# A change to a kernel

A Trainium2 kernel in raw Bass. Each change is traced through the code before it is run; then its result is given, and at the end why.

## The kernel

This version passes the check below. Parts that the changes do not touch are left out, as marked.

~~~python
from contextlib import ExitStack
import numpy as np
import concourse.bass as bass
from concourse import mybir
F32 = mybir.dt.float32
F32R = mybir.dt.float32r
BF16 = mybir.dt.bfloat16
I32 = mybir.dt.int32
U32 = mybir.dt.uint32
ALU = mybir.AluOpType
ACT = mybir.ActivationFunctionType
AX_X = mybir.AxisListType.X
P = 128
D = 128
B, S, SC = 16, 256, 64
T = B * S // P
UPS = S // P
XH, XD = 16, 8
XP = XH // 2
HALF = D // 2
LH, LD, WIN = 8, 64, 64
LP = LH // 2
INNER = LH * LD
# ... lines 24 to 50 left out
def constants():
# ... lines 52 to 55 left out
    tri = np.zeros((P, P), f)
# ... lines 57 to 59 left out
    causal = np.zeros((P, SC), f)
# ... lines 61 to 77 left out
def after(eng, sem, count):
    if count > 0:
        eng.wait_ge(sem, count)
def settle(eng, totals):
    for sem, count in totals:
        eng.wait_ge(sem, count)
class Shared:
    def __init__(self, nc, a, out, ctx):
        self.nc, self.a, self.out, self.ctx = nc, a, out, ctx
        def sb(name, cols, dt=F32, rows=P):
            return ctx.enter_context(nc.sbuf_tensor(name, [rows, cols], dt))
        self.x, self.y = sb("x", T * D), sb("y", T * D)
        self.c32 = sb("c32", a["c32"].shape[1])
        self.c16 = sb("c16", a["c16"].shape[1], BF16)
# ... lines 92 to 94 left out
        self.own = c32[:, o:o + XH // 2]
        o += XH // 2
        self.halves = c32[:, o:o + 2]
        o += 2
        self.iota = c32[:, o:o + E]
        o += E
        self.cos_t, self.sin_t = c32[:, o:o + nt], c32[:, o + nt:o + 2 * nt]
        o += 2 * nt
        self.tri, self.causal = c32[:, o:o + P], c32[:, o + P:o + P + SC]
        self.ident16 = c16[:, 0:P]
        self.lmask = c16[:, P:].rearrange("p (u n) -> p u n", u=UPS)
        self.small = sb("small", 64)
# ... lines 107 to 113 stand in the diff
        self.kT = [sb(f"kT{l}", 2 * B * SC, F32R) for l in range(2)]
# ... lines 115 to 120 stand in the diff
        self.mw1, self.mw2 = sb("mw1", 2 * HID), sb("mw2", 3 * D)
        self.vec = sb("vec", 8)
        self.ones_row = sb("ones_row", P, F32, 1)
        self.w1, self.w2, self.rw = sb("w1", CH * P), sb("w2", CH * D), sb("rw", E)
        self.s_aw, self.s_mw, self.s_ew = (ctx.enter_context(nc.semaphore(i)) for i in ("aw", "mw", "ew"))
        self.n_aw, self.n_mw = 16 * 8, 16 * 13
    def sem(self, name):
        return self.ctx.enter_context(self.nc.semaphore(name))
def tok(t, n):
    return t[:, D * n:D * n + D]
def col(v):
    return v.rearrange("(p o) -> p o", o=1)
def load_twice(eng, dst, src, signal):
    for e in range(2):
        eng.dma_start(dst.rearrange("p (i e c) -> p i e c", i=2, e=2)[:, :, e, :], src.rearrange("p (i c) -> p i c", i=2))\
            .then_inc(signal, 16)
def load_bias_twice(eng, dst, src, signal):
    for e in range(2):
        for i in range(2):
            eng.dma_start(dst[HALF * e:HALF * e + HALF, i:i + 1], col(src[HALF * i:HALF * i + HALF])).then_inc(signal, 16)
class Phase:
    def __init__(self, g, name):
        self.g, self.name = g, name
        self.mem, self.taken = ExitStack(), [{}, {}]
    def sb(self, label, cols, dt=F32, rows=P):
        return self.mem.enter_context(self.g.nc.sbuf_tensor(f"{self.name}_{label}", [rows, cols], dt))
    def many(self, label, n, cols, dt=F32):
        return [self.sb(f"{label}{i}", cols, dt) for i in range(n)]
    def bank(self, label, at, n=1):
# ... lines 150 to 153 left out
    def take(self, pe, l, label):
        for sem, count in self.taken[l][label]:
            pe.wait_ge(sem, count)
    def close(self):
        self.mem.close()
def load_attention_weights(sp, g, l):
# ... lines 160 to 163 left out
    for i, name in enumerate(("L0_ffn_q_scale", "L0_ffn_k_scale")):
        v = a[name][l]
        sp.dma_start(g.scl[:, LD * i:LD * i + LD], v.partition_broadcast(P)).then_inc(g.s_aw, 16)
        lo = 2 * LD + LD * i
        sp.dma_start(g.scl[:, lo:lo + LD // 2], v[LD // 2:LD].partition_broadcast(P)).then_inc(g.s_aw, 16)
        sp.dma_start(g.scl[:, lo + LD // 2:lo + LD], v[0:LD // 2].partition_broadcast(P)).then_inc(g.s_aw, 16)
def load_mlp_weights(sp, g, l):
    a, bias = g.a, g.a["L0_ffn_b1"][l]
    sp.dma_start(g.mw1[:, :], a["L0_ffn_w1"][l]).then_inc(g.s_mw, 16)
    sp.dma_start(g.vec[:, 0:1], col(a["L0_ffn_ln_g"][l])).then_inc(g.s_mw, 16)
    sp.dma_start(g.vec[:, 1:2], col(a["L0_ffn_ln_b"][l])).then_inc(g.s_mw, 16)
    for c, k in enumerate(HCH):
        sp.dma_start(g.mw2[0:k, D * c:D * c + D], a["L0_ffn_w2"][l][P * c:P * c + k, :]).then_inc(g.s_mw, 16)
        sp.dma_start(g.vec[0:k, 2 + c:3 + c], col(bias[P * c:P * c + k])).then_inc(g.s_mw, 16)
        sp.dma_start(g.vec[0:k, 5 + c:6 + c], col(bias[HID + P * c:HID + P * c + k])).then_inc(g.s_mw, 16)
# ... lines 179 to 185 left out
class Norm:
    def __init__(self, g, name):
        self.g = g
        self.s_st, self.s_rs, self.s_nm = (g.sem(f"{name}_{i}") for i in ("stats", "rstd", "norm"))
    def stats(self, v, k, t, src):
        after(v, self.s_nm, k - 1)
        v.bn_stats(t[:, 0:6], src).then_inc(self.s_st, 1)
        v.wait_ge(self.s_st, 2 * k + 1)
        v.bn_aggr(t[:, 6:8], t[:, 0:6]).then_inc(self.s_st, 1)
    def rstd(self, g, k, t):
        g.wait_ge(self.s_st, 2 * k + 2)
        after(g, self.s_nm, k - 1)
        g.tensor_scalar(t[:, 8:9], t[:, 7:8], 1e-5, None, ALU.add).then_inc(self.s_rs, 1)
        g.wait_ge(self.s_rs, 2 * k + 1)
        g.tensor_tensor(t[:, 9:10], t[:, 8:9], self.g.neg_half, ALU.pow).then_inc(self.s_rs, 1)
    def norm(self, v, k, t, dst, src):
        v.wait_ge(self.s_rs, 2 * k + 2)
        v.tensor_scalar(dst, src, t[:, 6:7], t[:, 9:10], ALU.subtract, ALU.mult).then_inc(self.s_nm, 1)
class Setup(Phase):
# ... lines 205 to 232 stand in the diff
                     self.g.a["x"].rearrange("b (u p) d -> p (b u) d", p=P)[:, lo:hi, :]).then_inc(self.s_x[i], 16)
    def sync(self, sp, l, s):
        g, a = self.g, self.g.a
        if s == -3:
            o = P + XH // 2 + 2 + E
            o2 = o + 2 * UPS * 2 * LD
# ... lines 239 to 260 stand in the diff
            load_bias_twice(sp, g.bq, a["L1_xattn_bq"], self.s_bq)
# ... lines 262 to 284 stand in the diff
                self.product_k(pe, 0, i)
# ... lines 286 to 344 stand in the diff
        v.tensor_tensor(g.vall[0][:, 512 * q:512 * q + 512].rearrange("p (b d) -> p b d", d=D),
                        self.ps_v0[q].rearrange("p (b d) -> p b d", d=D),
                        self.maskw[:, 4 * q:4 * q + 4].unsqueeze(2).broadcast_to([P, 4, D]), ALU.mult).then_inc(self.s_ve, 1)
    def vector(self, v, l, s):
        g = self.g
        if s == -3:
            v.wait_ge(self.s_mc, 32)
            v.tensor_scalar(g.maskc[:, :], self.maskci[:, :], 0.0, None, ALU.not_equal).then_inc(self.s_md, 1)
# ... lines 353 to 360 stand in the diff
            v.wait_ge(self.s_md, 4)
# ... lines 362 to 378 stand in the diff
            for t, value in ((g.ones_row[:, :], 1.0), (g.neg_half, -0.5), (g.one, 1.0)):
                p.memset(t, value).then_inc(self.s_clear, 1)
# ... lines 381 to 389 stand in the diff
LAG = 8
class Cross(Phase):
    def __init__(self, g):
        super().__init__(g, "x")
        self.s_z, self.s_h, self.s_hc, self.s_q, self.s_qc, self.s_kb, self.s_pr, self.s_cr, self.s_qr, self.s_vb, self.s_s, \
            self.s_e, self.s_t, self.s_tc, self.s_o, self.s_oc, self.s_w, self.s_up, self.s_sm, self.s_ot, self.s_on, \
            self.s_nt, self.s_nc, self.s_ln, self.s_ly, self.s_rs, self.s_hn, self.s_yn = (g.sem(f"x_{i}") for i in (
                "z", "h", "hc", "q", "qc", "kb", "pr", "cr", "qr", "vb", "s", "e", "t", "tc", "o", "oc", "w", "up", "sm",
                "ot", "on", "nt", "nc", "ln", "ly", "rs", "hn", "yn"))
        self.khl, self.khm = self.many("khl", 2, XH * SC, F32R), self.many("khm", 2, XH * SC, F32R)
        self.qhh, self.qlm = self.many("qhh", 2, 2 * P, F32R), self.many("qlm", 2, 2 * P, F32R)
        self.h, self.hT = self.many("h", 2, D), self.many("hT", 2, D)
        self.vpair = self.many("vpair", 2, XP * 32)
        self.e, self.eT = self.many("e", 2, XH * SC), self.many("eT", 2, XH * SC)
        self.od = self.many("od", 2, 2 * P)
        self.on, self.onT = self.many("on", 2, D), self.many("onT", 2, D)
        self.st, self.stat = self.many("st", 4, 32), self.many("stat", 2, 2 * XH)
        self.banks = []
        for l, (s, t, x, q, o, w) in enumerate(((0, 2, 4, 5, 6, 7), (4, 2, 6, 7, 0, 1))):
            self.banks.append([self.bank(f"ps_s{l}", s, 2), self.bank(f"ps_t{l}", t, 2), self.bank(f"ps_x{l}", x),
                               self.bank(f"ps_q{l}", q), self.bank(f"ps_o{l}", o), self.bank(f"ps_w{l}", w)])
    def rooted(self, l, n):
        return 3 * ((T + LAG) * l + n + 1)
# ... lines 413 to 416 left out
    def tensor(self, pe, l, s):
        g = self.g
        ps_s, ps_t, ps_x, ps_q, ps_o, ps_w = self.banks[l]
        n = s - 3
        if 0 <= n < T:
# ... lines 422 to 426 left out
            pe.wait_ge(self.s_cr, 4 * (l + 1))
# ... lines 428 to 430 left out
            rows = HALF + 1 if l or n % 2 else P
            for i in range(2):
                dst, at, half = ps_s[:, 512 * i:512 * i + 512], slice(512 * i, 512 * i + 512), slice(P * i, P * i + P)
# ... lines 434 to 437 left out
        if 0 <= n < T:
# ... lines 439 to 442 left out
            if n == 0:
                self.take(pe, l, "q")
                pe.wait_ge(self.setup.s_wq[l], 32)
# ... lines 446 to 449 left out
        if 0 <= n < T:
# ... lines 451 to 455 left out
            pe.transpose(ps_w[:, P:2 * P], self.on[n % 2][:, :], g.ident).then_inc(self.s_nt, 1)
# ... lines 457 to 487 left out
        if 0 <= n < T:
            k = T * l + n
            pe.wait_ge(self.s_nc, k + 1)
            if n == 0:
                pe.wait_ge(self.setup.s_wo[l], 16 * (l + 1))
            m = pe.matmul(ps_w[:, 0:D], self.onT[n % 2][:, :], g.wo[l][:, :], start=True, stop=not l)
            if l:
                m = pe.matmul(ps_w[:, 0:D], g.ones_row[:, :], g.bfc[:, :], start=False, stop=True)
            m.then_inc(self.s_w, 1)
        n = s - 1
        if 0 <= n < T:
            k = T * l + n
            pe.wait_ge(self.s_hn, k + 1)
            after(pe, self.s_hc, k)
            if n == 0:
                self.take(pe, l, "x")
                pe.wait_ge(self.setup.s_id, 16)
            pe.transpose(ps_x[:, 0:P], self.h[n % 2][:, :], g.ident).then_inc(self.s_h, 1)
# ... lines 506 to 511 stand in the diff
            act.wait_ge(self.s_rs, self.rooted(l, n))
            after(act, self.s_h, k - 1)
            act.activation(self.h[n % 2][:, :], tok(g.x, n), ACT.Identity, bias=t[:, 20:21], scale=t[:, 18:19]).then_inc(self.s_hn, 1)
        m = n - LAG
        if not l and 0 <= m < T:
            t = self.st[n % 4]
            act.wait_ge(self.s_rs, self.rooted(0, n))
            act.activation(tok(g.y, m), tok(g.x, m), ACT.Identity, bias=t[:, 21:22], scale=t[:, 19:20]).then_inc(self.s_yn, 1)
        n = s - 5
        if 0 <= n < T:
# ... lines 522 to 524 left out
            act.activation(self.eT[n % 2][:, :], ps_t[:, :], ACT.Copy).then_inc(self.s_tc, 1)
        n = s - 2
        if 0 <= n < T:
# ... lines 528 to 530 left out
            act.activation(self.hT[n % 2][:, :], ps_x[:, 0:P], ACT.Copy).then_inc(self.s_hc, 1)
        n = s - 1
        if 0 <= n < T and n % 2 == 0:
            k, b = T * l + n, n // 2
            act.wait_ge(self.s_cr, 4 * (l + 1))
            act.wait_ge(self.setup.s_mk, 1 + l)
            after(act, self.s_s, k - 2)
            act.activation(self.khm[b % 2][HALF:HALF + 1, :].rearrange("p (h k) -> p h k", k=SC),
                           g.padrow[l][HALF:HALF + 1, SC * b:SC * b + SC].unsqueeze(1).broadcast_to([1, XH, SC]), ACT.Copy)\
# ... lines 540 to 545 left out
        if 0 <= n < T:
            k = T * l + n
            act.wait_ge(self.s_q, k + 1)
            if l and n == 0:
                act.wait_ge(self.setup.s_bq, 64)
            after(act, self.s_s, k - 1)
            for i in range(2 if l else 1):
                at = slice(P * i, P * i + P) if l else slice(0, 2 * P)
                q = act.activation(self.qhh[n % 2][:, at], ps_q[:, at], ACT.Identity, bias=g.bq[:, i:i + 1] if l else 0.0)
            q.then_inc(self.s_qc, 1)
        n = s - 6
        if 0 <= n < T:
# ... lines 558 to 564 stand in the diff
            act.wait_ge(self.s_o, k + 1)
            after(act, self.s_ot, k - 1)
            act.activation(self.od[n % 2][:, :], ps_o[:, 0:2 * P], ACT.Copy).then_inc(self.s_oc, 1)
# ... lines 568 to 581 stand in the diff
            v.wait_ge(self.s_sm, 2 * k + 1)
            after(v, self.s_t, k - 1)
            v.tensor_tensor(self.e[n % 2][:, :].rearrange("p (h k) -> p h k", k=SC), ps_s[:, :].rearrange("p (h k) -> p h k", k=SC),
                            self.stat[n % 2][:, 0:XH].unsqueeze(2).broadcast_to([P, XH, SC]), ALU.add).then_inc(self.s_sm, 1)
        n = s - 6
        o4 = ps_o[:, 256:512].rearrange("p (r c) -> p r c", c=32)
        inv = self.stat[n % 2][:, XH:2 * XH].rearrange("p (r e) -> p r e", e=2)
        if 0 <= n < T:
# ... lines 590 to 592 left out
        if 0 <= s - 7 < T:
            m = s - 7
            v.wait_ge(self.s_w, T * l + m + 1)
            if m == 0:
                v.wait_ge(self.setup.s_tanh, 1)
            v.scalar_tensor_tensor(out=tok(g.x, m), in0=ps_w[:, 0:D], scalar=g.tg[:, l:l + 1], in1=tok(g.x, m),
                                   op0=ALU.mult, op1=ALU.add).then_inc(self.s_up, 1)
        if 0 <= n < T:
# ... lines 601 to 603 left out
            v.tensor_tensor(self.on[n % 2][:, :].rearrange("p (r e d) -> p r e d", e=2, d=XD),
                            o4[:, :, 0:16].rearrange("p r (e d) -> p r e d", e=2),
                            inv.unsqueeze(3).broadcast_to([P, XP, 2, XD]), ALU.mult).then_inc(self.s_on, 1)
        n = s
        if 0 <= n < T:
# ... lines 609 to 611 left out
            elif n in self.setup.x_parts:
                v.wait_ge(self.setup.s_x[self.setup.x_parts.index(n)], 16)
# ... lines 614 to 632 left out
        if 0 <= n < T:
# ... lines 634 to 637 left out
            if l:
                for i in range(2):
                    at = slice(P * i, P * i + P)
# ... lines 641 to 645 left out
    def roots(self, p, l, n):
        t, lo, hi = self.st[n % 4], 0 if n < T else 1, 2 if not l and n >= LAG else 1
# ... lines 648 to 652 left out
        if hi == 2:
            p.wait_ge(self.s_ly, 2 * (n - LAG) + 2)
            after(p, self.s_yn, n - LAG - 3)
        p.tensor_scalar(t[:, 16 + lo:16 + hi], both[:, lo:hi, 1], 1e-5, None, ALU.add).then_inc(self.s_rs, 1)
# ... lines 657 to 663 left out
    def gpsimd(self, p, l, s):
        g = self.g
        if s == -3:
# ... lines 667 to 669 left out
            if l:
                for t in self.vpair:
                    p.tensor_copy(t[:, :].rearrange("p (r c) -> p r c", c=32)[:, :, 16:18],
                                  g.halves.unsqueeze(1).broadcast_to([P, XP, 2])).then_inc(self.s_z, 1)
                p.wait_ge(self.s_z, 6)
        n = s - 1
        if 0 <= n < (T if l else T + LAG):
            self.roots(p, l, n)
        n = s - 3
        if 0 <= n < T and n % 2 == 0:
# ... lines 680 to 682 left out
            if n == 0:
                p.wait_ge(self.setup.s_id, 16)
            p.wait_ge(self.setup.s_v1 if l else self.setup.s_ve, min((b + 1) // 4 + 1, 4))
            for i in range(2):
                if i:
                    p.wait_ge(self.s_vb, base + 1)
                src = tok(g.vall[l], b if i else (b + 1) % B)[SC * i:SC * i + SC, :].rearrange("p (r e d) -> p r e d", e=2, d=XD)[:, :, i, :]
                dst = self.vpair[b % 2][SC * i:SC * i + SC, :].rearrange("p (r c) -> p r c", c=32)
                p.tensor_copy(dst[:, :, XD * i:XD * i + XD], src).then_inc(self.s_vb, 1)
            p.wait_ge(self.s_vb, base + 2)
            if not l:
                p.tensor_tensor(self.vpair[b % 2][:, :].rearrange("p (r c) -> p r c", c=32)[:, :, 16:18],
                                g.halves.unsqueeze(1).broadcast_to([P, XP, 2]),
                                g.maskc[:, b:b + 1].unsqueeze(2).broadcast_to([P, XP, 2]), ALU.mult).then_inc(self.s_vb, 1)
# ... lines 697 to 708 stand in the diff
                                    src[:, i, :].unsqueeze(1).broadcast_to([rows, XH // 2, SC]),
                                    g.own[0:rows, :].unsqueeze(2).broadcast_to([rows, XH // 2, SC]), ALU.mult)
            m.then_inc(self.s_kb, 1)
            p.wait_ge(self.s_kb, k + 1)
def load_shifted(sp, h, s_d, src, n, k):
    r = n % UNROLL
    sp.dma_start(h[r][:, 0:64], src[:, D * n:D * n + 64]).then_inc(s_d[r], 16)
    sp.dma_start(h[r][1:P, 64:D], src[0:P - 1, D * n + 64:D * n + D]).then_inc(s_d[r], 16)
    if n % 2:
        sp.dma_start(h[r][0:1, 64:D], src[P - 1:P, D * n - 64:D * n]).then_inc(s_d[r], 16)
def landed(k):
    return (48 if k % 2 else 32) * (k // UNROLL + 1)
class Local(Phase):
    def __init__(self, g):
        super().__init__(g, "a")
        self.mem = g.ctx
        self.s_tab, self.s_z, self.s_h, self.s_hc, self.s_vc, self.s_t, self.s_kc, self.s_s, self.s_en, self.s_et, self.s_o, \
            self.s_oc, self.s_y, self.s_yc, self.s_qk, self.s_v, self.s_sq, self.s_r, self.s_ss, self.s_n, self.s_hr, \
            self.s_wh, self.s_wr, self.s_nq, self.s_qc, self.s_mx, self.s_e, self.s_ec = (g.sem(f"a_{i}") for i in (
                "tab", "z", "h", "hc", "vc", "t", "kc", "s", "en", "et", "o", "oc", "y", "yc", "qk", "v", "sq", "r", "ss", "n",
                "hr", "wh", "wr", "nq", "qc", "mx", "e", "ec"))
        self.s_d, self.s_vx = [g.sem(f"a_d{i}") for i in range(UNROLL)], [g.sem(f"a_vx{i}") for i in range(2)]
        nt = UPS * 2 * LD
        self.rtab = self.sb("rtab", 2 * nt)
        self.h = self.many("h", UNROLL, D)
        self.hT, self.hTr = self.many("hT", UNROLL, D, F32R), self.many("hTr", UNROLL, D, F32R)
        self.wqh, self.wqr = self.sb("wqh", 3 * INNER, F32R), self.sb("wqr", 3 * INNER, F32R)
# ... lines 736 to 749 left out
    def sync(self, sp, l, s):
# ... lines 751 to 753 left out
        if 0 <= n < T:
# ... lines 755 to 757 left out
            else:
                sp.wait_ge(self.cross.s_yn, n + 1)
# ... lines 760 to 772 left out
    def scores(self, pe, ps_s, pair, e, x, u, b):
        rows, at = slice(LD * e, LD * e + LD), P * (LP * e + pair)
# ... lines 775 to 784 left out
    def tensor(self, pe, l, s):
        g = self.g
        ps_qk, ps_t, ps_a, ps_b, ps_s = self.banks[l]
# ... lines 788 to 794 left out
        if 0 <= n < T:
# ... lines 796 to 800 left out
            self.project_h(pe, ps_b[:, :], n, 1024).then_inc(self.s_v, 1)
# ... lines 802 to 852 left out
        if 0 <= n < T:
# ... lines 854 to 860 left out
            pe.transpose(ps_a[:, 0:P], self.h[n % UNROLL][:, :], g.ident).then_inc(self.s_h, 1)
        n = s - 6
        if 0 <= n < T:
# ... lines 864 to 869 left out
            for pair in range(LP):
                for x in range(2):
                    vv = self.vx[b % 2] if 2 * u + x == 2 else self.vt[n % UNROLL]
                    for e in range(2):
                        at = P * (LP * e + pair) + WIN * x
# ... lines 875 to 893 left out
    def scalar(self, act, l, s):
        g = self.g
        ps_qk, ps_t, ps_a, ps_b, ps_s = self.banks[l]
        if s == -3:
# ... lines 898 to 900 left out
            act.activation(self.wqh[:, :], g.wqkv[:, :], ACT.Copy).then_inc(self.s_wh, 1)
        n = s - 4
        if 0 <= n < T:
            k, u, b = T * l + n, n % 2, n // 2
            rows = slice(0, WIN) if u else slice(WIN, P)
            act.wait_ge(self.s_v, k + 1)
            after(act, self.s_o, k - 2)
            act.activation(self.vx[b % 2][rows, :], ps_b[rows, :], ACT.Copy).then_inc(self.s_vx[u], 1)
            act.activation(self.vt[n % UNROLL][:, :], ps_b[:, :], ACT.Copy).then_inc(self.s_vc, 1)
# ... lines 910 to 916 left out
        if 0 <= n < T:
# ... lines 918 to 920 left out
            act.activation(self.kTr[b % 2][:, :].rearrange("p (r t) -> p r t", t=S)[:, :, P * u:P * u + P],
                           ps_t[:, 512:1024].rearrange("p (r t) -> p r t", t=P), ACT.Copy).then_inc(self.s_kc, 1)
        n = s
        if 0 <= n < T:
# ... lines 925 to 927 left out
            act.activation(self.hT[n % UNROLL][:, :], ps_a[:, 0:P], ACT.Copy).then_inc(self.s_hc, 1)
# ... lines 929 to 945 left out
        if 0 <= n < T:
# ... lines 947 to 949 left out
            act.activation(self.eT[n % 2][:, :], ps_t[:, :], ACT.Copy).then_inc(self.s_ec, 1)
    def rotate(self, v, ps_qk, n, k, i):
        nt, at, u = UPS * 2 * LD, slice(INNER * i, INNER * i + INNER), n % 2
        qk, out1, out2 = (t[:, at].rearrange("p (h d) -> p h d", d=LD) for t in (ps_qk, self.rot[u], self.rot2))
        lo = 2 * LD * u + LD * i
        cos_, sin_ = self.rtab[:, lo:lo + LD], self.rtab[:, nt + lo:nt + lo + LD]
        v.tensor_tensor(out1, qk, cos_.unsqueeze(1).broadcast_to([P, LH, LD]), ALU.mult).then_inc(self.s_r, 1)
# ... lines 957 to 960 left out
    def vector(self, v, l, s):
        g = self.g
        ps_qk, ps_t, ps_a, ps_b, ps_s = self.banks[l]
        nt = UPS * 2 * LD
        if s == -3:
# ... lines 966 to 968 left out
            for u in range(UPS):
                for i, src in enumerate((g.cos_t, g.sin_t)):
                    w = 2 * LD
                    v.tensor_tensor(self.rtab[:, nt * i + w * u:nt * i + w * u + w], src[:, w * u:w * u + w],
                                    g.scl[:, w * i:w * i + w], ALU.mult).then_inc(self.s_tab, 1)
            v.wait_ge(self.s_tab, 4 * (l + 1))
        if s == -2:
            v.wait_ge(self.s_wh, l + 1)
            v.tensor_tensor(self.wqr[:, :], g.wqkv[:, :], self.wqh[:, :], ALU.subtract).then_inc(self.s_wr, 1)
# ... lines 978 to 983 left out
        if 0 <= n < T:
            v.wait_ge(self.s_y, T * l + n + 1)
            v.tensor_tensor(tok(g.y, n), ps_a[:, 0:D], tok(g.y, n), ALU.add).then_inc(self.s_yc, 1)
# ... lines 987 to 994 left out
        if 0 <= n < T:
# ... lines 996 to 1002 left out
            v.tensor_tensor(stat[:, 24:32].rearrange("p (e r) -> p e r", e=2), stat[:, 0:8].rearrange("p (e r) -> p e r", e=2),
                            stat[:, 48:56].rearrange("p (r e) -> p e r", e=2), ALU.mult).then_inc(self.s_mx, 1)
# ... lines 1005 to 1018 left out
        if 0 <= n < T:
# ... lines 1020 to 1022 left out
            v.tensor_copy(self.oT[n % 2][:, :], ps_b[:, :]).then_inc(self.s_oc, 1)
        n = s
        if 0 <= n < T:
# ... lines 1026 to 1028 left out
            v.tensor_tensor(self.hTr[r][:, :], ps_a[:, 0:P], self.hT[r][:, :], ALU.subtract).then_inc(self.s_hr, 1)
# ... lines 1030 to 1037 left out
        if 0 <= n < T:
            k, r = T * l + n, self.rot[n % 2][:, 0:INNER]
            v.wait_ge(self.s_r, 4 * k + 2)
            v.tensor_tensor(r, r, self.rot2[:, 0:INNER], ALU.add).then_inc(self.s_nq, 1)
# ... lines 1042 to 1045 left out
    def gpsimd(self, p, l, s):
# ... lines 1047 to 1059 left out
        if 0 <= n < T:
# ... lines 1061 to 1066 left out
            p.tensor_tensor(t[:, 48:64], t[:, 32:48], g.neg_half.broadcast_to([P, 16]), ALU.pow).then_inc(self.s_n, 1)
            p.wait_ge(self.s_r, 4 * k + 4)
            p.tensor_tensor(r, r, self.rot2[:, INNER:], ALU.add).then_inc(self.s_n, 1)
        n = s - 2
        if 0 <= n < T:
# ... lines 1072 to 1074 left out
            p.tensor_tensor(r, r, t[:, 56:64].unsqueeze(2).broadcast_to([P, LH, LD]), ALU.mult).then_inc(self.s_n, 1)
class Mlp(Phase):
    def __init__(self, g):
        super().__init__(g, "f")
        self.mem = g.ctx
        self.s_z, self.s_t, self.s_hc, self.s_g, self.s_a, self.s_y, self.s_yc, self.s_gl, self.s_ac, self.s_up = (
            g.sem(f"f_{i}") for i in ("z", "t", "hc", "g", "a", "y", "yc", "gl", "ac", "up"))
        self.s_d = [g.sem(f"f_d{i}") for i in range(UNROLL)]
# ... lines 1083 to 1104 left out
    def tensor(self, pe, l, s):
        g = self.g
        ps_x, ps_g, ps_a, ps_y = self.banks[l]
# ... lines 1108 to 1130 left out
        if 0 <= n < T:
# ... lines 1132 to 1139 left out
            m.then_inc(self.s_g, 1)
# ... lines 1141 to 1147 left out
    def scalar(self, act, l, s):
        g = self.g
        ps_x, ps_g, ps_a, ps_y = self.banks[l]
# ... lines 1151 to 1161 left out
        if 0 <= n < T:
            k, u = T * l + n, n % 2
            act.wait_ge(self.s_g, k + 1)
            after(act, self.s_ac, 3 * (k - 1))
            for c, w in enumerate(HCH):
                act.activation(self.gl[u][0:w, P * c:P * c + P], ps_g[u][0:w, P * c:P * c + P], ACT.Gelu,
                               bias=g.vec[0:w, 5 + c:6 + c]).then_inc(self.s_gl, 1)
    def vector(self, v, l, s):
        g = self.g
        ps_x, ps_g, ps_a, ps_y = self.banks[l]
# ... lines 1172 to 1175 left out
        if 0 <= n < T:
# ... lines 1177 to 1180 left out
            for c, w in enumerate(HCH):
                at = slice(P * c, P * c + P)
                v.scalar_tensor_tensor(out=self.act[u][0:w, at], in0=ps_a[u][0:w, at], scalar=g.vec[0:w, 2 + c:3 + c],
                                       in1=self.gl[u][0:w, at], op0=ALU.add, op1=ALU.mult).then_inc(self.s_ac, 1)
# ... lines 1185 to 1189 left out
        if l and 0 <= n < T:
            v.wait_ge(self.s_yc, T + n + 1)
            v.scalar_tensor_tensor(out=tok(g.x, n), in0=self.yo[n % 2][:, :], scalar=g.tg[:, 2:3], in1=tok(g.x, n),
                                   op0=ALU.mult, op1=ALU.add).then_inc(self.s_up, 1)
        n = s - 8
        if 0 <= n < T:
# ... lines 1196 to 1199 left out
            v.tensor_tensor(dst, ps_y[n % 2][:, 0:D], tok(g.y, n), ALU.add).then_inc(self.s_yc, 1)
# ... lines 1201 to 1216 left out
class Experts(Phase):
    def __init__(self, g):
        super().__init__(g, "m")
        self.s_t, self.s_hc, self.s_r, self.s_p, self.s_y, self.s_up, self.s_h, self.s_re, self.s_sq, self.s_top, self.s_comb, \
            self.s_yw, self.s_out = (g.sem(f"m_{i}") for i in (
# ... lines 1222 to 1275 left out
    def scalar(self, act, l, s):
        n = s - 2
        if 0 <= n < T:
# ... lines 1279 to 1281 left out
            act.activation(self.hT[n % 2][:, :], self.ps_x[:, 0:P], ACT.Copy).then_inc(self.s_hc, 1)
# ... lines 1283 to 1296 left out
    def vector(self, v, l, s):
# ... lines 1298 to 1301 left out
        if later:
            v.wait_ge(self.s_comb, 4 * n + 4)
            v.wait_ge(self.s_y, n + 1)
            v.tensor_tensor(self.yw[n % 2][:, :].rearrange("p (e d) -> p e d", d=D),
                            self.ps_y[:, :].rearrange("p (e d) -> p e d", d=D),
                            rt[:, 40:48].unsqueeze(2).broadcast_to([P, E, D]), ALU.mult).then_inc(self.s_yw, 1)
# ... lines 1308 to 1311 left out
        if 0 <= s < T:
            v.wait_ge(self.cross.s_up, T + s + 1)
# ... lines 1314 to 1328 left out
        if top:
            v.wait_ge(self.s_top, 6 * i + 3)
            v.tensor_tensor(t[:, 18:19], t[:, 8:9], t[:, 9:10], ALU.add).then_inc(self.s_top, 1)
        if later:
            v.wait_ge(self.s_yw, 2 * n + 2)
            v.scalar_tensor_tensor(out=tok(g.x, n), in0=self.ys[n % 2][:, :], scalar=g.tg[:, 3:4], in1=tok(g.x, n),
                                   op0=ALU.mult, op1=ALU.add).then_inc(self.s_up, 1)
        if top:
            v.wait_ge(self.s_top, 6 * i + 4)
            v.tensor_scalar(t[:, 18:19], t[:, 18:19], 1e-20, None, ALU.add).then_inc(self.s_top, 1)
            v.wait_ge(self.s_top, 6 * i + 5)
            v.reciprocal(t[:, 19:20], t[:, 18:19]).then_inc(self.s_top, 1)
    def gpsimd(self, p, l, s):
# ... lines 1342 to 1345 left out
        if 0 <= n < T:
            t = self.rt[n % 2]
            p.wait_ge(self.s_top, 6 * n + 6)
            p.tensor_scalar(t[:, 20:22], t[:, 8:10], t[:, 19:20], None, ALU.mult).then_inc(self.s_comb, 1)
            p.wait_ge(self.s_comb, 4 * n + 1)
            p.tensor_scalar(t[:, 24:32], g.iota, t[:, 16:17], t[:, 20:21], ALU.is_equal, ALU.mult).then_inc(self.s_comb, 1)
            p.wait_ge(self.s_comb, 4 * n + 2)
            p.tensor_scalar(t[:, 32:40], g.iota, t[:, 17:18], t[:, 21:22], ALU.is_equal, ALU.mult).then_inc(self.s_comb, 1)
            p.wait_ge(self.s_comb, 4 * n + 3)
            p.tensor_tensor(t[:, 40:48], t[:, 24:32], t[:, 32:40], ALU.add).then_inc(self.s_comb, 1)
def build(nc, a, out):
    with ExitStack() as ctx:
        g = Shared(nc, a, out, ctx)
        setup = Setup(g)
        setup.close()
        experts = Experts(g)
        experts.close()
        local, mlp = Local(g), Mlp(g)
        local.late()
        local.close()
        cross = Cross(g)
# ... lines 1367 to 1374 stand in the diff
        for l in range(2):
            k = T * (l + 1)
            mlp.taken[l] = {"x": [(local.s_sq, 2 * k), (local.s_r, 4 * k)], "g": [(local.s_e, 8 * k)],
                            "a": [(local.s_ec, k), (local.s_qc, k), (local.s_kc, k)],
                            "y": [(local.s_yc, k), (local.s_oc, k), (local.s_vc, k)] + [(s, k // 2) for s in local.s_vx]}
        local.taken[1] = {"qk": [(mlp.s_gl, 3 * T)], "a": [(mlp.s_hc, T)], "b": [(mlp.s_hc, T)], "t": [(mlp.s_ac, 3 * T)],
                          "s": [(mlp.s_yc, T)]}
        cross.taken[1] = {"x": [(mlp.s_hc, 2 * T)], "q": [(mlp.s_hc, 2 * T)], "s": [(mlp.s_gl, 6 * T)], "t": [(mlp.s_ac, 6 * T)],
                          "o": [(mlp.s_yc, 2 * T)], "w": [(mlp.s_yc, 2 * T)]}
        experts.taken[0] = {"x": [(cross.s_hc, 2 * T)], "r": [(cross.s_qc, 2 * T), (cross.s_qr, 2 * T)],
                            "h": [(cross.s_sm, 4 * T), (cross.s_oc, 2 * T), (cross.s_on, 4 * T)], "y": [(cross.s_tc, 2 * T)]}
        stages, start = [], 0
        for stage, l, later in ((setup, 0, 0), (cross, 0, 0), (local, 0, T + 3), (mlp, 0, T), (local, 1, T + 4), (mlp, 1, T),
                                (cross, 1, T + 3), (experts, 0, T + 3)):
# ... lines 1389 to 1393 left out
        def _(sp):
            for step in steps:
                for stage, l, start in reversed(stages):
                    stage.sync(sp, l, step - start)
        @block.tensor
        def _(pe):
            for step in steps:
                for stage, l, start in reversed(stages):
# ... lines 1402 to 1407 stand in the diff
        @block.vector
        def _(v):
            for step in steps:
                for stage, l, start in reversed(stages):
                    stage.vector(v, l, step - start)
        @block.gpsimd
        def _(p):
            for step in steps:
                for stage, l, start in reversed(stages):
                    stage.gpsimd(p, l, step - start)
_AS_IS = ["x", "mask_BxS2_if1", "mask_BxS2_ik0", "g_xattn", "g_ffn", "L0_ffn_wqkv", "L0_ffn_q_scale", "L0_ffn_k_scale",
          "L0_ffn_wo", "L0_ffn_ln_g", "L0_ffn_ln_b", "L0_ffn_w1", "L0_ffn_b1", "L0_ffn_w2", "L0_ffn_b2", "L1_xattn_bq",
          "L1_xattn_bk", "L1_xattn_bv", "L1_xattn_bfc", "L1_ffn_w1", "L1_ffn_w2"]
_TRANSPOSED = {"L0_xattn_WqT": "L0_xattn_Wq", "L0_xattn_WkT": "L0_xattn_Wk", "L0_xattn_WvT": "L0_xattn_Wv",
               "L0_xattn_WoT": "L0_xattn_Wo", "L1_xattn_WqT": "L1_xattn_Wq", "L1_xattn_WkT": "L1_xattn_Wk",
               "L1_xattn_WvT": "L1_xattn_Wv", "L1_xattn_WfcT": "L1_xattn_Wfc", "router_wT": "L1_ffn_router_w"}
def kernel(**inputs):
# ... lines 1425 to 1429 left out
    arrays["ctxT"] = np.ascontiguousarray(np.asarray(inputs["ctx_1024"]).reshape(B * SC, D).T)
    arrays["mask0T"] = np.ascontiguousarray(np.asarray(inputs["mask_BxS2_if1"]).T)
# ... lines 1432 to 1441 left out
~~~

## The check

Each version is built for the chip and then run in the instruction-level simulator with its race detector on. The run must end, and the outputs must be finite and agree with the reference within bounds. A version can fail by a data race, a semaphore race, a deadlock, NaN or inf, wrong values, a read of memory that it has not written, or a refusal by the build. The simulator fills memory that was never written with NaN and refuses most reads of bytes that still belong to an earlier tile.

## Change 1, to the kernel above

~~~diff
--- before.py
+++ after.py
@@ -107,7 +107,7 @@
         small = self.small
         self.neg_half, self.one = small[:, 0:1], small[:, 1:2]
         self.tg, self.graw = small[:, 2:6], small[:, 6:10]
-        self.bq = small[:, 10:12]
+        self.bq, self.bk, self.bvc = small[:, 10:12], small[:, 12:14], small[:, 14:15]
         self.wq = [sb(f"wq{l}", 2 * D) for l in range(2)]
         self.wk = [sb(f"wk{l}", 2 * D) for l in range(2)]
         self.wo = [sb(f"wo{l}", D) for l in range(2)]
@@ -115,6 +115,7 @@
         self.vall = [sb(f"vall{l}", B * D) for l in range(2)]
         self.padrow = [sb(f"padrow{l}", B * SC, BF16) for l in range(2)]
         self.maskc = sb("maskc", B)
+        self.mask1 = sb("mask1", B * SC, BF16)
         self.bfc = sb("bfc", D, F32, 1)
         self.wqkv, self.lwo = sb("wqkv", 3 * INNER), sb("lwo", LP * D)
         self.scl = sb("scl", 4 * LD)
@@ -205,28 +206,27 @@
     def __init__(self, g):
         super().__init__(g, "c")
         self.s_key, self.s_val, self.s_id, self.s_tri, self.s_row0, self.s_row1, self.s_mc, self.s_g, self.s_val1, self.s_key1, \
-            self.s_bq, self.s_rest, self.s_clear, self.s_tanh, self.s_c16, self.s_k, self.s_ks, self.s_kl, self.s_md, self.s_cm, \
-            self.s_bc, self.s_mk, self.s_vp, self.s_ve, self.s_vq, self.s_v1, self.s_mr = (g.sem(f"c_{i}") for i in (
+            self.s_bq, self.s_rest, self.s_clear, self.s_tanh, self.s_c16, self.s_k, self.s_ks, self.s_kl, self.s_md, \
+            self.s_bk, self.s_km, self.s_mk, self.s_vp, self.s_ve, self.s_vq, self.s_v1, self.s_mr = (g.sem(f"c_{i}") for i in (
                 "key", "val", "id", "tri", "row0", "row1", "mc", "g", "val1", "key1", "bq", "rest", "clear", "tanh", "c16", "k",
-                "ks", "kl", "md", "cm", "bc", "mk", "vp", "ve", "vq", "v1", "mr"))
+                "ks", "kl", "md", "bk", "km", "mk", "vp", "ve", "vq", "v1", "mr"))
         self.s_x = [g.sem(f"c_x{i}") for i in range(3)]
         self.s_wq, self.s_wo = [g.sem(f"c_wq{i}") for i in range(2)], [g.sem(f"c_wo{i}") for i in range(2)]
         self.x_parts = (0, 4, 16, T)
         self.c16f = self.sb("c16f", g.a["c16"].shape[1])
-        self.ctxT, self.ctxm = self.sb("ctxT", B * SC), self.sb("ctxm", B * SC)
+        self.ctxT = self.sb("ctxT", B * SC)
         self.wv = self.many("wv", 2, D)
-        self.bv, self.bk = self.sb("bv", D, F32, 1), self.sb("bk", 2 * D, F32, 1)
-        self.maski, self.mrow = self.many("maski", 2, B * SC, I32), self.sb("mrow", B * SC, F32, 1)
+        self.maski = self.many("maski", 2, B * SC, I32)
         self.maskci, self.maskw = self.sb("maskci", B, I32), self.sb("maskw", B)
         self.ps_a, self.ps_b, self.ps_c = self.bank("ps_a", 0, 2), self.bank("ps_b", 2, 2), self.bank("ps_c", 6, 2)
-        self.ps_k = [[self.ps_a, self.ps_b], [self.ps_c, self.ps_c]]
-        self.ps_v0 = [t[:, 512 * i:512 * i + 512] for t in (self.ps_c, self.ps_b) for i in range(2)]
-        self.ps_v1 = [self.ps_b[:, 512 * i:512 * i + 512] for i in (0, 1, 0, 1)]
+        self.ps_k = [[self.ps_a, self.ps_b], [self.ps_b, self.ps_c]]
+        self.ps_v0 = [t[:, 512 * i:512 * i + 512] for t in (self.ps_c, self.ps_a) for i in range(2)]
+        self.ps_v1 = [t[:, 512 * i:512 * i + 512] for t in (self.ps_b, self.ps_c) for i in range(2)]
     def totals(self):
-        return [(self.s_key, 48), (self.s_val, 16), (self.s_id, 16), (self.s_tri, 16), (self.s_row0, 16), (self.s_row1, 32),
-                (self.s_mc, 32), (self.s_g, 32), (self.s_val1, 32), (self.s_key1, 64), (self.s_bq, 64), (self.s_rest, 32),
+        return [(self.s_key, 48), (self.s_val, 16), (self.s_id, 16), (self.s_tri, 16), (self.s_row0, 16), (self.s_row1, 16),
+                (self.s_mc, 32), (self.s_g, 32), (self.s_val1, 16), (self.s_key1, 32), (self.s_bk, 80), (self.s_bq, 64), (self.s_rest, 32),
                 (self.s_clear, 3), (self.s_tanh, 1), (self.s_c16, 1), (self.s_k, 4), (self.s_ks, 4), (self.s_kl, 4), (self.s_md, 4),
-                (self.s_cm, 1), (self.s_bc, 1), (self.s_mk, 2), (self.s_mr, 1), (self.s_vp, 4), (self.s_ve, 4), (self.s_vq, 4), (self.s_v1, 4)]
+                (self.s_mk, 2), (self.s_mr, 1), (self.s_vp, 4), (self.s_ve, 4), (self.s_vq, 4), (self.s_v1, 4)]
     def load_x(self, sp, i):
         lo, hi = self.x_parts[i:i + 2]
         sp.dma_start(self.g.x[:, D * lo:D * hi].rearrange("p (t d) -> p t d", d=D),
@@ -239,22 +239,21 @@
             sp.dma_start(self.ctxT[:, :], a["ctxT"]).then_inc(self.s_key, 16)
             self.load_x(sp, 0)
             sp.dma_start(g.c32[:, 0:o], a["c32"][:, 0:o]).then_inc(self.s_id, 16)
-            rows = [a[i].rearrange("b s -> (b s)").rearrange("(o n) -> o n", o=1) for i in ("mask_BxS2_if1", "mask_BxS2_ik0")]
-            sp.dma_start(self.maski[0][HALF:HALF + 1, :], rows[0]).then_inc(self.s_row0, 16)
-            for p in (0, HALF):
-                sp.dma_start(self.maski[1][p:p + 1, :], rows[1]).then_inc(self.s_row1, 16)
             sp.dma_start(g.c32[:, o2:], a["c32"][:, o2:]).then_inc(self.s_tri, 16)
+            masks = [a[i].rearrange("b s -> (b s)") for i in ("mask_BxS2_if1", "mask_BxS2_ik0")]
+            sp.dma_start(self.maski[0][HALF:HALF + 1, :], masks[0].rearrange("(o n) -> o n", o=1)).then_inc(self.s_row0, 16)
             for i in range(2):
                 sp.dma_start(self.maskci[SC * i:SC * i + SC, :], a["mask0T"]).then_inc(self.s_mc, 16)
+            load_twice(sp, g.wk[1][:, :], a["L1_xattn_WkT"], self.s_key1)
+            load_bias_twice(sp, g.bk, a["L1_xattn_bk"], self.s_bk)
             sp.dma_start(self.wv[1][:, :], a["L1_xattn_WvT"]).then_inc(self.s_val1, 16)
-            sp.dma_start(self.bv[:, :], a["L1_xattn_bv"].rearrange("(o d) -> o d", o=1)).then_inc(self.s_val1, 16)
-            load_twice(sp, g.wk[1][:, :], a["L1_xattn_WkT"], self.s_key1)
-            load_twice(sp, self.bk[:, :], a["L1_xattn_bk"].rearrange("(o d) -> o d", o=1), self.s_key1)
+            sp.dma_start(g.bvc, col(a["L1_xattn_bv"])).then_inc(self.s_bk, 16)
             sp.dma_start(g.wo[0][:, :], a["L0_xattn_WoT"]).then_inc(self.s_wo[0], 16)
             self.load_x(sp, 1)
             sp.dma_start(g.graw[:, 0:2], a["g_xattn"].partition_broadcast(P)).then_inc(self.s_g, 16)
             sp.dma_start(g.graw[:, 2:4], a["g_ffn"].partition_broadcast(P)).then_inc(self.s_g, 16)
             self.load_x(sp, 2)
+            sp.dma_start(self.maski[1][:, :], masks[1].partition_broadcast(P)).then_inc(self.s_row1, 16)
             load_twice(sp, g.wq[1][:, :], a["L1_xattn_WqT"], self.s_wq[1])
             sp.dma_start(g.wo[1][:, :], a["L1_xattn_WfcT"]).then_inc(self.s_wo[1], 16)
             sp.dma_start(g.bfc[:, :], a["L1_xattn_bfc"].rearrange("(o d) -> o d", o=1)).then_inc(self.s_wo[1], 16)
@@ -262,23 +261,17 @@
             sp.dma_start(self.c16f[:, :], a["c16"]).then_inc(self.s_rest, 16)
             sp.dma_start(g.c32[:, o:o2], a["c32"][:, o:o2]).then_inc(self.s_rest, 16)
     def product_k(self, pe, l, i):
-        g, src = self.g, (self.ctxT, self.ctxm)[l]
         for j in range(2):
             at = slice(512 * j, 512 * j + 512)
-            if l:
-                pe.matmul(self.ps_k[l][i][:, at], self.bk[:, P * i:P * i + P], self.mrow[:, at], start=True, stop=False)
-            m = pe.matmul(self.ps_k[l][i][:, at], g.wk[l][:, P * i:P * i + P], src[:, at], start=not l, stop=True)
+            m = pe.matmul(self.ps_k[l][i][:, at], self.g.wk[l][:, P * i:P * i + P], self.ctxT[:, at], start=True, stop=True)
         m.then_inc(self.s_k, 1)
     def product_v(self, pe, l, q, ps):
-        if l:
-            pe.matmul(ps, self.g.ones_row[:, :], self.bv[:, :].unsqueeze(1).broadcast_to([1, 4, D]), start=True, stop=False)
         for i in range(4):
             b = 4 * q + i
             for lo, at, n in ((0, SC * b - SC, P),) if b else ((0, SC * (B - 1), SC), (SC, 0, SC)):
-                m = pe.matmul(ps[lo:lo + n, D * i:D * i + D], self.ctxT[:, at:at + n], self.wv[l][:, :], start=not l, stop=not l or i == 3)
+                m = pe.matmul(ps[lo:lo + n, D * i:D * i + D], self.ctxT[:, at:at + n], self.wv[l][:, :], start=True, stop=True)
         return m
     def tensor(self, pe, l, s):
-        g = self.g
         if s == -3:
             pe.wait_ge(self.s_key, 48)
             for i in range(2):
@@ -286,59 +279,54 @@
             pe.wait_ge(self.s_val, 16)
             for q in range(2):
                 self.product_v(pe, 0, q, self.ps_v0[q]).then_inc(self.s_vp, 1)
-        if s == 0:
-            pe.wait_ge(self.s_clear, 1)
-            pe.wait_ge(self.s_mr, 1)
+        if s == 1:
             pe.wait_ge(self.s_kl, 1)
-            for j in range(2):
-                at = slice(512 * j, 512 * j + 512)
-                m = pe.matmul(self.ps_a[:, at], g.ones_row[:, :], self.mrow[:, at], start=True, stop=True)
-            m.then_inc(self.s_bc, 1)
-            pe.wait_ge(self.s_kl, 2)
             for q in (2, 3):
                 self.product_v(pe, 0, q, self.ps_v0[q]).then_inc(self.s_vp, 1)
-        if s in (1, 2):
-            if s == 1:
-                pe.wait_ge(self.s_val1, 32)
-            for i in range(2):
-                q = 2 * (s - 1) + i
-                if s == 1:
-                    pe.wait_ge(self.s_ve, 3 + i)
-                else:
-                    pe.wait_ge(self.s_v1, 1 + i)
+        if s == 2:
+            pe.wait_ge(self.s_key1, 32)
+            pe.wait_ge(self.s_kl, 2)
+            self.product_k(pe, 1, 0)
+            pe.wait_ge(self.s_ve, 2)
+            self.product_k(pe, 1, 1)
+        if s == 3:
+            pe.wait_ge(self.s_val1, 16)
+            for q in range(4):
+                pe.wait_ge(self.s_kl, 3 + q // 2)
                 self.product_v(pe, 1, q, self.ps_v1[q]).then_inc(self.s_vq, 1)
-        if s == 2:
-            pe.wait_ge(self.s_key1, 64)
-            pe.wait_ge(self.s_cm, 1)
-            pe.wait_ge(self.s_ve, 2)
-            self.product_k(pe, 1, 0)
-        if s == 3:
-            pe.wait_ge(self.s_kl, 3)
-            self.product_k(pe, 1, 1)
+    def loads(self, act):
+        g, a = self.g, self.g.a
+        load_twice(act, g.wk[0][:, :], a["L0_xattn_WkT"], self.s_key)
+        act.dma_start(self.wv[0][:, :], a["L0_xattn_WvT"]).then_inc(self.s_val, 16)
+        load_twice(act, g.wq[0][:, :], a["L0_xattn_WqT"], self.s_wq[0])
     def copy_k(self, act, l, i):
         act.wait_ge(self.s_k, 2 * l + i + 1)
-        act.activation(self.g.kT[l][:, B * SC * i:B * SC * i + B * SC], self.ps_k[l][i][:, :], ACT.Copy).then_inc(self.s_ks, 1)
+        act.activation(self.g.kT[l][:, B * SC * i:B * SC * i + B * SC], self.ps_k[l][i][:, :], ACT.Identity,
+                       bias=self.g.bk[:, i:i + 1] if l else 0.0).then_inc(self.s_ks, 1)
     def scalar(self, act, l, s):
         g, a = self.g, self.g.a
         if s == -3:
-            load_twice(act, g.wk[0][:, :], a["L0_xattn_WkT"], self.s_key)
-            act.dma_start(self.wv[0][:, :], a["L0_xattn_WvT"]).then_inc(self.s_val, 16)
-            load_twice(act, g.wq[0][:, :], a["L0_xattn_WqT"], self.s_wq[0])
             for i in range(2):
                 self.copy_k(act, 0, i)
-        if s in (2, 3):
-            for q in (2 * s - 4, 2 * s - 3):
+        if s in (3, 4):
+            for q in (2 * s - 6, 2 * s - 5):
                 act.wait_ge(self.s_vq, q + 1)
                 act.activation(g.vall[1][:, 512 * q:512 * q + 512], self.ps_v1[q], ACT.Copy).then_inc(self.s_v1, 1)
-        if s in (3, 4):
-            self.copy_k(act, 1, s - 3)
-        if s == 4:
+        if s == 2:
+            act.wait_ge(self.s_bk, 80)
+            for i in range(2):
+                self.copy_k(act, 1, i)
+        if s == 5:
             act.wait_ge(self.s_g, 32)
             act.activation(g.tg, g.graw, ACT.Tanh).then_inc(self.s_tanh, 1)
     def small_parts(self, v, l, i):
         v.wait_ge(self.s_ks, 2 * l + i + 1)
-        low = self.g.kT[l][HALF:P, B * SC * i:B * SC * i + B * SC]
-        v.tensor_tensor(low, self.ps_k[l][i][HALF:P, :], low, ALU.subtract).then_inc(self.s_kl, 1)
+        low, src = self.g.kT[l][HALF:P, B * SC * i:B * SC * i + B * SC], self.ps_k[l][i][HALF:P, :]
+        if l:
+            v.scalar_tensor_tensor(out=low, in0=src, scalar=self.g.bk[HALF:P, i:i + 1], in1=low, op0=ALU.add, op1=ALU.subtract)\
+                .then_inc(self.s_kl, 1)
+        else:
+            v.tensor_tensor(low, src, low, ALU.subtract).then_inc(self.s_kl, 1)
     def masked_v(self, v, q):
         g = self.g
         v.wait_ge(self.s_vp, q + 1)
@@ -353,8 +341,6 @@
             for rows, to, at in ((slice(SC, P), slice(0, B), slice(0, B)), (slice(0, SC), slice(1, B), slice(0, B - 1)),
                                  (slice(0, SC), slice(0, 1), slice(B - 1, B))):
                 v.tensor_scalar(self.maskw[rows, to], self.maskci[rows, at], 0.0, None, ALU.not_equal).then_inc(self.s_md, 1)
-            v.wait_ge(self.s_row1, 32)
-            v.tensor_scalar(self.mrow[:, :], self.maski[1][0:1, :], 0.0, None, ALU.not_equal).then_inc(self.s_mr, 1)
         if s == 0:
             for i in range(2):
                 self.small_parts(v, 0, i)
@@ -362,17 +348,19 @@
             for q in range(2):
                 self.masked_v(v, q)
         if s == 1:
-            v.wait_ge(self.s_bc, 1)
-            v.tensor_tensor(self.ctxm[:, :], self.ctxT[:, :], self.ps_a[:, :], ALU.mult).then_inc(self.s_cm, 1)
             for q in (2, 3):
                 self.masked_v(v, q)
-        if s in (3, 4):
-            self.small_parts(v, 1, s - 3)
+        if s == 3:
+            for i in range(2):
+                self.small_parts(v, 1, i)
+        if s == 6:
+            v.wait_ge(self.s_row1, 16)
+            v.tensor_scalar(g.mask1[:, :], self.maski[1][:, :], 0.0, None, ALU.not_equal).then_inc(self.s_mr, 1)
+            self.pad_row(v, 1)
     def pad_row(self, p, l):
         row = slice(HALF, HALF + 1)
         p.tensor_scalar(self.g.padrow[l][row, :], self.maski[l][row, :], 0.0, -1e10 * XD ** 0.5 if l else PADDED,
                         ALU.is_equal, ALU.mult).then_inc(self.s_mk, 1)
-        p.wait_ge(self.s_mk, l + 1)
     def gpsimd(self, p, l, s):
         g = self.g
         if s == -3:
@@ -381,9 +369,16 @@
             p.wait_ge(self.s_clear, 3)
             p.wait_ge(self.s_row0, 16)
             self.pad_row(p, 0)
-        if s == 2:
-            p.wait_ge(self.s_row1, 32)
-            self.pad_row(p, 1)
+            p.wait_ge(self.s_mk, 1)
+        if s in (2 * T + 10, 2 * T + 16):
+            i = (s - 2 * T - 10) // 6
+            if i == 0:
+                p.wait_ge(self.s_mr, 1)
+                p.wait_ge(self.s_kl, 4)
+            else:
+                p.wait_ge(self.s_km, 1)
+            k = g.kT[1][:, B * SC * i:B * SC * i + B * SC]
+            p.tensor_tensor(k, k, g.mask1[:, :], ALU.mult).then_inc(self.s_km, 1)
         if s == 4:
             p.wait_ge(self.s_rest, 32)
             p.tensor_copy(g.c16[:, :], self.c16f[:, :]).then_inc(self.s_c16, 1)
@@ -506,6 +501,14 @@
     def scalar(self, act, l, s):
         g = self.g
         _, ps_t, ps_x, ps_q, ps_o, ps_w = self.banks[l]
+        if s == -3:
+            act.wait_ge(self.setup.s_tri, 16)
+            for t in self.qlm:
+                act.activation(t[HALF:P, :].rearrange("p (i t) -> p i t", i=2),
+                               g.tri[HALF:P, :].unsqueeze(1).broadcast_to([HALF, 2, P]), ACT.Copy).then_inc(self.s_cr, 1)
+            for t in self.khm:
+                act.activation(t[HALF:P, :].rearrange("p (h k) -> p h k", k=SC),
+                               g.causal[HALF:P, :].unsqueeze(1).broadcast_to([HALF, XH, SC]), ACT.Copy).then_inc(self.s_cr, 1)
         n = s - 1
         if 0 <= n < T:
             k, t = T * l + n, self.st[n % 4]
@@ -558,7 +561,7 @@
             k = T * l + n
             act.wait_ge(self.s_nt, k + 1)
             after(act, self.s_w, k - 1)
-            act.activation(self.onT[n % 2][:, :], ps_w[:, P:2 * P], ACT.Copy).then_inc(self.s_nc, 1)
+            act.activation(self.onT[n % 2][:, :], ps_w[:, P:2 * P], ACT.Identity, bias=g.bvc if l else 0.0).then_inc(self.s_nc, 1)
         n = s - 5
         if 0 <= n < T:
             k = T * l + n
@@ -568,14 +571,6 @@
     def vector(self, v, l, s):
         g = self.g
         ps_s, _, _, ps_q, ps_o, ps_w = self.banks[l]
-        if s == -3:
-            v.wait_ge(self.setup.s_tri, 16)
-            for t in self.qlm:
-                v.tensor_copy(t[HALF:P, :].rearrange("p (i t) -> p i t", i=2), g.tri[HALF:P, :].unsqueeze(1).broadcast_to([HALF, 2, P]))\
-                    .then_inc(self.s_cr, 1)
-            for t in self.khm:
-                v.tensor_copy(t[HALF:P, :].rearrange("p (h k) -> p h k", k=SC),
-                              g.causal[HALF:P, :].unsqueeze(1).broadcast_to([HALF, XH, SC])).then_inc(self.s_cr, 1)
         n = s - 4
         if 0 <= n < T:
             k = T * l + n
@@ -697,12 +692,17 @@
         n = s - 1
         if 0 <= n < T:
             k, b = T * l + n, n // 2
-            blk, rows = ((self.khl, P), (self.khm, HALF))[n % 2]
+            blk, rows = ((self.khm, HALF), (self.khl, P))[n % 2]
             after(p, self.s_s, T * l + 2 * b - 2)
             if n == 0:
                 p.wait_ge(self.s_cr, 4 * (l + 1))
                 p.wait_ge(self.setup.s_id, 16)
-                p.wait_ge(self.setup.s_kl, 2 * l + 2)
+                if l:
+                    p.wait_ge(self.setup.s_km, 2)
+                else:
+                    p.wait_ge(self.setup.s_ks, 2)
+            if n == 1 and not l:
+                p.wait_ge(self.setup.s_kl, 2)
             src = g.kT[l][0:rows, :].rearrange("p (i n) -> p i n", i=2)[:, :, SC * b:SC * b + SC]
             for i in range(2):
                 m = p.tensor_tensor(blk[b % 2][0:rows, 512 * i:512 * i + 512].rearrange("p (h k) -> p h k", k=SC),
@@ -1367,8 +1367,8 @@
         cross.close()
         cross.setup = local.setup = setup
         cross.mlp, local.cross, local.mlp, mlp.local, experts.cross = mlp, cross, mlp, local, cross
-        cross.taken[0] = {"x": [], "q": [], "s": [(setup.s_cm, 1)], "t": [(setup.s_v1, 4)],
-                          "o": [(setup.s_ks, 4), (setup.s_kl, 4)], "w": [(setup.s_ks, 4), (setup.s_kl, 4)]}
+        cross.taken[0] = {"x": [], "q": [], "s": [(setup.s_ve, 4)], "t": [(setup.s_v1, 2)],
+                          "o": [(setup.s_v1, 3)], "w": [(setup.s_v1, 4)]}
         local.taken[0] = {"a": [(cross.s_hc, T)], "qk": [(cross.s_sm, 2 * T)], "t": [(cross.s_tc, T)],
                           "b": [(cross.s_qc, T), (cross.s_qr, T)],
                           "s": [(cross.s_oc, T), (cross.s_on, 2 * T), (cross.s_nc, T), (cross.s_up, T)]}
@@ -1402,6 +1402,7 @@
                     stage.tensor(pe, l, step - start)
         @block.scalar
         def _(act):
+            setup.loads(act)
             for step in steps:
                 for stage, l, start in reversed(stages):
                     stage.scalar(act, l, step - start)
~~~

### Trace

1. Hunks in order.
- Shared: `bk` (small cols 12:14), `bvc` (col 14), and `mask1` [128,1024] BF16, 2 KiB.
- Setup init: `s_cm`, `s_bc` become `s_bk`, `s_km`. `ctxm`, `bv`, `bk`, `mrow` are dropped. ps_k[1]=[b,c], ps_v0 on c,a, ps_v1 on b,c (a = banks 0,1; b = 2,3; c = 6,7). Totals are edited.
- sync: the loads are reordered, and `maski[1]` is loaded into 128 partitions.
- product_k/product_v: the bias matmuls and masked context go.
- tensor: setup steps 1, 2 and 3 are rewritten.
- scalar: `loads` is hoisted; copy_k and small_parts add bk.
- vector: mask1 and pad row 1 at step 6. gpsimd: kT[1] times mask1 at steps 2T+10 and 2T+16.
- Cross: tri/causal fills move from vector to scalar, onT gets bias bvc, and the khl/khm build order is swapped.
- build: cross.taken[0] changes, and `setup.loads(act)` runs first.

2. Names and counts. T = 32. The semaphore tuple has 10+9+8 = 27 targets and 27 labels. `s_bk`: load_bias_twice makes four DMAs (64) and bvc one (16), so 80; the only partial consumer is `act.wait_ge(self.s_bk, 80)`, the full total. `s_key1` 32, `s_val1` 16 and `s_row1` 16 match one load each. `s_key` stays 32 from ACT plus 16 from SP. A 16-wide completion on two queues is harmless because only the full 48 is awaited.

3. PSUM by bank in setup. PE at -3 writes K0 into 0,1 and 2,3, then V0 q0,q1 into 6 and 7. At 1, `pe.wait_ge(self.s_kl, 1)` precedes q2,q3 into 0,1; s_kl=1 follows `v.wait_ge(self.s_ks, 1)`, so both ACT and DVE have left ps_a. At 2, s_kl≥2 frees 2,3 for K1 half 0; `s_ve`≥2 frees 6,7 for half 1. At 3, q0,q1 wait s_kl≥3 (banks 2,3), and q2,q3 wait s_kl≥4 (6,7). ACT reads bank 2 only after s_vq≥1 while PE moves to bank 3. No pair of engines shares a bank at once.

4. Handover to cross 0. Banks are s=0,1; t=2,3; o=6; w=7. s waits s_ve 4, whose last reads are q2,q3 from banks 0,1. t waits s_v1 2, the reads of 2,3. o waits s_v1 3, the read of 6. w waits s_v1 4, the read of 7. Each threshold names exactly the last reader, and the older K1 readers are covered by the PE waits of step 3.

5. Could the new order deadlock? Within a step, cross runs before setup. ACT at -3 waits `s_tri` before copy_k, but the weight loads were already issued by `setup.loads(act)`, and SP issues its loads unasked. GpSimd cross n=0 (step 1) needs s_cr 4 and s_ks 2, both ACT at -3; n=1 (step 2) needs s_kl 2, DVE at 0. PE scores n=0 at step 3 need the K blocks and s_ve 4 (DVE step 1). ACT setup step 2 needs s_k 3 and 4 from PE step 2, which needs s_kl 2 and s_ve 2. PE setup step 3 needs s_kl 3 and 4 from DVE step 3, which needs s_ks from ACT step 2. ACT steps 3 and 4 follow, before the PE transposes and o products (ACT consumes both at step 5). No cycle among printed waits; the q-side stages' exact steps are partly left out.

6. `s_mk` is now incremented by GpSimd (pad row 0) and DVE (step 6). Can DVE's increment meet the waits for 1? GpSimd waits s_mk≥1 at -3 before its K blocks, and ACT waits it at step 1 before pad row 0. DVE at step 6 first runs cross.vector(6), which has consumed scores built from those K blocks. The first increment and first waits therefore precede the second increment; ACT's later waits for 1 find a value already reached. The wait for 2 in layer 1 needs both.

7. Mask of kT[1]. The writers are copy_k (ACT) and small_parts (DVE); GpSimd waits s_mr 1 and s_kl 4, the latter reached through s_ks 4. The first product is at step 74, the second at 80 after s_km 1. If each start adds the listed `later`, cross 1 begins at 35+32+36+32+35 = 170; even so, the order rests on `p.wait_ge(self.setup.s_km, 2)` on the same queue that issues the products earlier. mask1 and kT are Shared, so nothing reuses them; leaving s_km out of totals is sound.

8. Are setup's own bytes reused too early? maski[1] is read at step 6. Totals include s_mr 1 and s_mk 2, which cover both reads. The settle call itself is in left-out lines. Setup loses four buffers, so it reaches less far into later phases; total growth is 2 KiB of Shared. The total cannot be formed from the printed lines.

9. Arithmetic. Old K1 was Wk(ctx·m)+bk·m; the new one is (Wk ctx+bk)·m, the same, with a 0/1 mask exact on both high and low parts. load_bias_twice gives row 64e+c the value bk[64i+c], matching load_twice's duplicated columns. small_parts gives (ps+bk)−high, all inputs starting at partition 64, in0 in PSUM and only one PSUM tensor. V bias: layer 1 normalises by sums over all keys (`g.halves` unmasked), so weights sum to 1 and bv may be added after normalising. onT partitions are channels in (r e d) order, matching col(bv). Identity with bias 0.0 at layer 0 equals Copy.

10. product_v with every start=True: block 0 writes partitions 0:64 and 64:128 separately. The Trainium skill's PSUM page states that first_mm clears bits, not data, over the bank and written quadrants; nothing accumulates here, so earlier columns survive.

11. Removed waits. PE no longer waits s_clear in Setup's `tensor`, yet reads ones_row in layer 1. GpSimd waits s_clear 3 before its K blocks, and PE has consumed those long before. DVE's s_tri wait goes, with its tri reads. bvc is read by ACT, which waited s_bk at step 2; DVE's bk read follows s_ks 3.

12. ACT fills at layer 1, step −3: could PE still read qlm/khm? ACT copied eT of the last layer-0 tile, produced by transposes that follow those scores through exp, and the Trainium skill says matmuls complete in program order. So the reads are over. In layer 0 the rows HALF:P are disjoint from GpSimd's khm rows 0:HALF.

13. Swapped blocks: even n builds khm from kT rows 0:64, needing only s_ks; DVE meanwhile writes rows 64:128. Odd n builds khl, after s_kl 2. Both wait the same s_s count (2b−2). Scores for tile 2b come after both builds; PE's s_kb threshold is left out, but tile 2b already needed both blocks.

14. Operands: GpSimd product F32R×BF16 in SBUF, in place; no PSUM. mask1 is written from I32 by DVE tensor_scalar, as padrow is.

15. Weighing: no fault found. The riskiest new access is GpSimd's in-place product on kT[1], closed by `p.wait_ge(self.s_kl, 4)` before it and the s_km 2 wait after. Remaining doubt is space and left-out waits. The forecast is that the version will pass.

Verdict before the run: it passes the check (chance of passing: 82 in 100).

### Result

The version passed the check. It also gave the right result on a Trainium2 chip.

## Why change 1 passed

A near version deadlocked:

~~~text
DeadlockException: Deadlock detected!
simulate(): machine quiescent with 9 timeline(s) still parked — deadlock:
  Core 0: ACT waits for PE, PE waits for ACT.
  Core 0: ACT is stuck at I-12211 (Activation, kernel.py:575): x_o (Sem218) is 0 and must be >= 1. PE I-903 (Matmult, kernel.py:467) would add 1, but comes 8 instructions after I-895, where PE is stuck; 63 more instructions would add to it.
  Core 0: PE is stuck at I-895 (EventSemaphore, just before kernel.py:467): c_ks (Sem119) is 3 and must be >= 4. ACT I-12213 (Activation, kernel.py:308) would add 1, but comes 1 instruction after I-12211, where ACT is stuck.
[cut]
~~~

From that version to this one (the hunks that bear on the fault; 3 others are left out):

~~~diff
--- before.py
+++ after.py
@@ -220,5 +220,5 @@
         self.maskci, self.maskw = self.sb("maskci", B, I32), self.sb("maskw", B)
         self.ps_a, self.ps_b, self.ps_c = self.bank("ps_a", 0, 2), self.bank("ps_b", 2, 2), self.bank("ps_c", 6, 2)
-        self.ps_k = [[self.ps_a, self.ps_b], [self.ps_c, self.ps_c]]
+        self.ps_k = [[self.ps_a, self.ps_b], [self.ps_b, self.ps_c]]
         self.ps_v0 = [t[:, 512 * i:512 * i + 512] for t in (self.ps_c, self.ps_a) for i in range(2)]
         self.ps_v1 = [t[:, 512 * i:512 * i + 512] for t in (self.ps_b, self.ps_c) for i in range(2)]
@@ -284,19 +284,15 @@
             for q in (2, 3):
                 self.product_v(pe, 0, q, self.ps_v0[q]).then_inc(self.s_vp, 1)
+        if s == 2:
+            pe.wait_ge(self.s_key1, 32)
             pe.wait_ge(self.s_kl, 2)
+            self.product_k(pe, 1, 0)
+            pe.wait_ge(self.s_ve, 2)
+            self.product_k(pe, 1, 1)
+        if s == 3:
             pe.wait_ge(self.s_val1, 16)
-            for q in range(2):
+            for q in range(4):
+                pe.wait_ge(self.s_kl, 3 + q // 2)
                 self.product_v(pe, 1, q, self.ps_v1[q]).then_inc(self.s_vq, 1)
-        if s == 2:
-            pe.wait_ge(self.s_ve, 2)
-            for q in (2, 3):
-                self.product_v(pe, 1, q, self.ps_v1[q]).then_inc(self.s_vq, 1)
-        if s in (3, 4):
-            if s == 3:
-                pe.wait_ge(self.s_key1, 32)
-                pe.wait_ge(self.s_v1, 4)
-            else:
-                pe.wait_ge(self.s_kl, 3)
-            self.product_k(pe, 1, s - 3)
     def loads(self, act):
         g, a = self.g, self.g.a
@@ -313,12 +309,12 @@
             for i in range(2):
                 self.copy_k(act, 0, i)
-        if s in (2, 3):
-            for q in (2 * s - 4, 2 * s - 3):
+        if s in (3, 4):
+            for q in (2 * s - 6, 2 * s - 5):
                 act.wait_ge(self.s_vq, q + 1)
                 act.activation(g.vall[1][:, 512 * q:512 * q + 512], self.ps_v1[q], ACT.Copy).then_inc(self.s_v1, 1)
-        if s in (4, 5):
-            if s == 4:
-                act.wait_ge(self.s_bk, 80)
-            self.copy_k(act, 1, s - 4)
+        if s == 2:
+            act.wait_ge(self.s_bk, 80)
+            for i in range(2):
+                self.copy_k(act, 1, i)
         if s == 5:
             act.wait_ge(self.s_g, 32)
@@ -355,14 +351,15 @@
             for q in (2, 3):
                 self.masked_v(v, q)
-        if s in (4, 5):
-            self.small_parts(v, 1, s - 4)
+        if s == 3:
+            for i in range(2):
+                self.small_parts(v, 1, i)
         if s == 6:
             v.wait_ge(self.s_row1, 16)
             v.tensor_scalar(g.mask1[:, :], self.maski[1][:, :], 0.0, None, ALU.not_equal).then_inc(self.s_mr, 1)
+            self.pad_row(v, 1)
     def pad_row(self, p, l):
         row = slice(HALF, HALF + 1)
         p.tensor_scalar(self.g.padrow[l][row, :], self.maski[l][row, :], 0.0, -1e10 * XD ** 0.5 if l else PADDED,
                         ALU.is_equal, ALU.mult).then_inc(self.s_mk, 1)
-        p.wait_ge(self.s_mk, l + 1)
     def gpsimd(self, p, l, s):
         g = self.g
@@ -1374,5 +1369,5 @@
         cross.mlp, local.cross, local.mlp, mlp.local, experts.cross = mlp, cross, mlp, local, cross
         cross.taken[0] = {"x": [], "q": [], "s": [(setup.s_ve, 4)], "t": [(setup.s_v1, 2)],
-                          "o": [(setup.s_ks, 4), (setup.s_kl, 4)], "w": [(setup.s_ks, 4), (setup.s_kl, 4)]}
+                          "o": [(setup.s_v1, 3)], "w": [(setup.s_v1, 4)]}
         local.taken[0] = {"a": [(cross.s_hc, T)], "qk": [(cross.s_sm, 2 * T)], "t": [(cross.s_tc, T)],
                           "b": [(cross.s_qc, T), (cross.s_qr, T)],
~~~

The place most easily broken is the PSUM handover to Cross layer 0. PE must wait until setup has left banks 6 and 7, but the increment it waits for must not stand on ACT behind work that needs PE's own result. This follows from the code: each queue runs in order, and each step runs `reversed(stages)`, so Cross comes before Setup.

In the near version `copy_k(1, 1)` stood in Setup's scalar step 5. At that step Cross first copies the first `ps_o`, after `act.wait_ge(self.s_o, k + 1)`. PE's "o" list asked for `(setup.s_ks, 4)` before producing that `ps_o`. The message shows this ring: ACT at I-12211 waits for x_o, and PE at I-895 waits for c_ks, which is 3. The missing increment, I-12213, comes after I-12211.

Here both `copy_k(1, i)` calls run at step 2 and the last readers of banks 6 and 7 are the `vall[1]` copies at step 4. "o" waits for `s_v1` 3 and "w" for 4, both issued before ACT's step 5 copy. Those copies need `s_vq` 3 and 4 from PE's setup step 3, gated by `s_kl` 4 from DVE's step 3, so the chain runs forward. The start offsets stand in left-out lines; the near message agrees with equal starts.

The trace in hindsight. Step 5 decided it, by placing ACT's `s_v1` copies at steps 3 and 4 and the consumption of `ps_o` at step 5; step 4 had matched each handover count to its bank's last reader. Step 5 left some q-side steps open, step 8 rested on the unseen settle call and an unformed space total, and step 13 on an unseen `s_kb` threshold. The result settles these for the simulator, and the version was also right on the chip. Step 5 did not spell out that a count reached only at ACT's step 5 would close the ring.

To carry over. When a PSUM handover wait is changed to a different increment, find where that increment stands in the issuing engine's queue and check that no earlier instruction there waits for what the waiting engine has yet to produce.
